# A change to a kernel

A Trainium2 kernel in raw Bass. Each change is traced through the code before it is run; then its result is given, and at the end why.

## The inputs

From the reference program:

~~~python
kernel_name = 'mk_xattn_ffn_d1_seqx_r8_43a415'
~~~

The reference program's inputs, by name, type and shape:

~~~text
x: float32 [128, 64, 128]
ctx_1024: float32 [128, 64, 128]
L0_xattn_Wq: float32 [128, 128]
L0_xattn_bq: float32 [128]
L0_xattn_Wk: float32 [128, 128]
L0_xattn_bk: float32 [128]
L0_xattn_Wv: float32 [128, 128]
L0_xattn_bv: float32 [128]
L0_xattn_Wo: float32 [128, 128]
L0_xattn_bo: float32 [128]
L0_ffn_Wr: float32 [8, 128]
L0_ffn_br: float32 [8]
L0_ffn_W1: float32 [8, 512, 128]
L0_ffn_b1: float32 [8, 512]
L0_ffn_W2: float32 [8, 128, 512]
L0_ffn_b2: float32 [8, 128]
~~~

## The kernel

This version passes the check below. Parts that the changes do not touch are left out, as marked.

~~~python
import concourse.bass as bass
from concourse import mybir
from contextlib import ExitStack
import numpy as np
P = 128
D = 128
SEQ = 64
BATCH = 128
TOK = BATCH * SEQ
NT = TOK // P
GT = 4
NG = NT // GT
GW = GT * P
H = 16
DK = D // H
HP = H // 2
E = 8
F = 512
FC = F // P
CAP = TOK + P
NB = TOK // P + E
PADS = NB - TOK // P
ROWS = E * CAP + PADS * P
KR = 4
RW = 2 * D + 4
ID = 2 * D
EPS = 1e-5
SCALE = float(1.0 / np.sqrt(np.float32(DK)))
C_ID, C_TRI, C_ONE, C_OB, C_JM, C_PREF, C_BASE, C_LIM, C_BLK, C_EPS, C_END = np.cumsum(
# ... lines 30 to 53 left out
        self.it, self.r, self.ring = it, r, ring
        self.n = it * ring + r
    def back(self, k):
        q, r = divmod(self.r - k, self.ring)
        return Step(self.it + q if q else self.it, r, self.ring)
def need(eng, sem, value):
    if not isinstance(value, int) or value > 0:
        eng.wait_ge(sem, value)
def steps(eng, first, last, ring, body, peel=0, tail=0):
    lo = -(-max(first, peel) // ring)
    hi = (last - tail) // ring
    for n in range(first, lo * ring):
        body(Step(n // ring, n % ring, ring))
    if hi - lo > 1:
        with eng.Fori(lo, hi) as it:
            for r in range(ring):
                body(Step(it, r, ring))
    else:
        hi = lo
    for n in range(hi * ring, last):
        body(Step(n // ring, n % ring, ring))
def build(nc, x, ctxT, wq, wk, wv, wo, bq, bk, bv, bo, wr, br, w1, b1, w2, b2, con, pad, ids, out):
    f32, i32 = mybir.dt.float32, mybir.dt.int32
    ALU, ACT, AX = mybir.AluOpType, mybir.ActivationFunctionType, mybir.AxisListType
    x_v = x.rearrange("(t p) d -> p t d", p=P)
    rows = nc.dram_tensor("rows", (ROWS, RW), f32).ap()
    ctx = ExitStack()
    with ctx:
        def sb(name, *shape, dt=f32):
            return ctx.enter_context(nc.sbuf_tensor(name, list(shape), dt))
        def sem(name):
            return ctx.enter_context(nc.semaphore(name))
        def sems(name, n):
            return [sem(f"{name}{i}") for i in range(n)]
        X = sb("X", P, NT, D)
        BIG = sb("BIG", P, 3 * TOK)
        QT = BIG[:, 0:TOK]
        KT = BIG[:, TOK:2 * TOK]
        V = BIG[:, 2 * TOK:3 * TOK]
        C = sb("C", P, C_END)
        ident, tri, ones = C[:, C_ID:C_ID + P], C[:, C_TRI:C_TRI + P], C[:, C_ONE:C_ONE + P]
        WQ, WK, WV, WO = (sb(n, P, D) for n in ("WQ", "WK", "WV", "WO"))
        BV, BO = sb("BV", P, D), sb("BO", P, D)
        BQK = sb("BQK", P, 2)
        WR, BR = sb("WR", P, E), sb("BR", P, E)
        STAT = sb("STAT", P, GT, 6)
        MS = sb("MS", P, 4, GT)
        MV = sb("MV", P, 2, 2, GT)
        SD = sb("SD", P, 2, GT)
        RSTD = sb("RSTD", P, GT)
        QS = sb("QS", P, KR, P)
        KJ = sb("KJ", P, KR, 2, 4, SEQ)
        KM = sb("KM", P, KR, 2, H, SEQ)
        SB = sb("SB", P, 2, H * SEQ)
        MX = sb("MX", P, 2, H)
        PT = sb("PT", P, 2, HP, P)
        XN = SB[:].rearrange("p r (t d) -> p (r t) d", d=D)[:, 0:2 * GT, :].rearrange("p (r t) d -> p r t d", r=2)
        XNT = SB[:, 1, :].rearrange("p (r w) -> p r w", r=2)
        CT = PT[:, 0].rearrange("p (r a) d -> p r (a d)", r=2)
        VP = sb("VP", P, 2, 2, HP, 32)
        RD = sb("RD", P, P)
        OT = sb("OT", P, 2, P)
        def big(at, *shape):
            n = int(np.prod(shape))
            v = BIG[:, at:at + n]
            if len(shape) == 2:
                v = v.rearrange("p (a b) -> p a b", a=shape[0])
            if len(shape) == 3:
                v = v.rearrange("p (a b c) -> p a b c", a=shape[0], b=shape[1])
            return v, at + n
        at = 0
        RG, at = big(at, 2, GT, RW)
        X1T, at = big(at, 2, GW)
        LG, at = big(at, GT, E)
        TOP, at = big(at, GT)
        HOT, at = big(at, 2, GT, E)
        PREF, at = big(at, GT, E)
        BASE, at = big(at, GT + 1, E)
        POS, at = big(at, GT, E)
        DEST, at = big(at, GT)
        PADR, at = big(at, RW)
        CMP, at = big(at, NB * E)
        TE, at = big(at, 6, E)
        TB, at = big(at, 4, NB)
        W2, at = big(at, E, FC, D)
        B1, at = big(at, E, FC)
        B2, at = big(at, E, D)
        W1, at = big(at, 4, F)
        RT, at = big(at, 4, RW)
        XT, at = big(at, 2, P)
        HT, at = big(at, 2, F)
        YO, at = big(at, 4, D)
        assert at <= 3 * TOK
        IDS = sb("IDS", P, NT, dt=i32)
        DESTI = sb("DESTI", P, 2, GT, dt=i32)
        TABI = sb("TABI", 1, 2, NB, dt=i32)
        CNTI = sb("CNTI", 1, E, dt=i32)
        PS = ctx.enter_context(nc.psum_tensor("PS", [P, 8 * 512], f32))
        def bank(k, n=1):
            return PS[:, 512 * k:512 * (k + n)]
        con_in, con2_in, w2_in = sem("con_in"), sem("con2_in"), sem("w2_in")
        x_in, ct_in = sems("x_in", 2), sems("ct_in", 2)
        stat_done, mv_done, sd_done, rstd_done, xn_done = (sem(n) for n in ("stat_done", "mv_done", "sd_done", "rstd_done", "xn_done"))
# ... lines 157 to 161 left out
        qs_in, km_in = sems("qs_in", KR), sems("km_in", KR)
        kj_done, vp_done = sem("kj_done"), sem("vp_done")
        s_done, mx_done, sub_done, exp_done = (sem(n) for n in ("s_done", "mx_done", "sub_done", "exp_done"))
        pt_done, pt_ready, od_done, rd_done, ot_ready = (sem(n) for n in ("pt_done", "pt_ready", "od_done", "rd_done", "ot_ready"))
        wo_done, x1_done = sem("wo_done"), sem("x1_done")
        half_done, gap_done, half2, gap2 = (sem(n) for n in ("half_done", "gap_done", "half2", "gap2"))
        stat2, mv2, sd2, rstd2, xn2 = (sem(n) for n in ("stat2", "mv2", "sd2", "rstd2", "xn2"))
        x1c_done, id_done, xt2_done, x1t_ready = (sem(n) for n in ("x1c_done", "id_done", "xt2_done", "x1t_ready"))
        lg_done, lg_ready, top_done, eq_done, pref_done, best_done, hot_done = (
            sem(n) for n in ("lg_done", "lg_ready", "top_done", "eq_done", "pref_done", "best_done", "hot_done"))
        rank_done, base_step, pos_done, posm_done, dest_done, desti_done = (
            sem(n) for n in ("rank_done", "base_step", "pos_done", "posm_done", "dest_done", "desti_done"))
        base_carry = sem("base_carry")
        routed, sent = sems("routed", 2), sem("sent")
        padr_in, pads_out, pad_out = sem("padr_in"), sem("pads_out"), sem("pad_out")
        cnt_ready, tab_step, tab_ready = sem("cnt_ready"), sem("tab_step"), sem("tab_ready")
        rt_in, w1_in, y_out = sems("rt_in", 4), sems("w1_in", 4), sems("y_out", 4)
        bx_done, bxt_ready, h_done, hb_done, h_ready = (sem(n) for n in ("bx_done", "bxt_ready", "h_done", "hb_done", "h_ready"))
# ... lines 180 to 182 left out
        def _(sp):
            for dst, src in ((C[:], con), (WQ[:], wq), (WK[:], wk), (WV[:], wv), (BQK[:, 0:1], bq),
                             (BQK[:, 1:2], bk), (WO[:], wo), (BV[:], bv), (BO[:], bo), (WR[:], wr),
                             (BR[:], br), (IDS[:], ids)):
                sp.dma_start(dst, src).then_inc(con_in, 16)
            def load_group(s):
                def go(before):
                    if before:
                        sp.wait_ge(stat_done, s.n - 1)
                    sp.dma_start(X[:, bass.ds(s.n * GT, GT), :], x_v[:, bass.ds(s.n * GT, GT), :]).then_inc(x_in[s.r], 16)
                    if before:
                        sp.wait_ge(v_done, s.n - 1)
                        sp.wait_ge(k_done, s.n - 1)
                    sp.dma_start(CT[:, s.r, :], ctxT[:, bass.ds(s.n * GW, GW)]).then_inc(ct_in[s.r], 16)
                go(not isinstance(s.n, int) or s.n >= 2)
            steps(sp, 0, NG, 2, load_group, peel=2)
            sp.wait_ge(q_kept, NG)
            sp.wait_ge(zeroed, 2)
            def spread(s):
                need(sp, s_done, s.n - KR + 1)
                sp.dma_start(QS[:, s.r, :], QT[:, bass.ds(s.n * P, P)]).then_inc(qs_in[s.r], 16)
                sp.wait_ge(kj_done, s.n + 1)
                for g in range(4):
                    r = slice(32 * g, 32 * g + 32)
                    sp.dma_start(KM[r, s.r, :, 4 * g:4 * g + 4, :], KJ[r, s.r]).then_inc(km_in[s.r], 16)
            steps(sp, 0, NT, KR, spread, peel=4)
            sp.wait_ge(vp_done, NT)
            for r in range(KR):
                sp.wait_ge(qs_in[r], 16 * (NT // KR))
            sp.dma_start(PADR[:], pad).then_inc(padr_in, 16)
            sp.dma_start(W2[:], w2).then_inc(w2_in, 16)
            sp.dma_start(B1[:], b1).then_inc(w2_in, 16)
            sp.dma_start(B2[:], b2).then_inc(w2_in, 16)
            sp.wait_ge(padr_in, 16)
            for k in range(PADS):
                sp.dma_start(rows[E * CAP + k * P:E * CAP + (k + 1) * P, :], PADR[:]).then_inc(pads_out, 16)
            sp.wait_ge(cnt_ready, 1)
            for e in range(E):
                end = sp.value_load(CNTI[0:1, e:e + 1], min_val=0, max_val=ROWS - P)
                sp.dma_start(rows[bass.ds(end, P), :], PADR[:]).then_inc(pads_out, 16)
            sp.wait_ge(tab_ready, 1)
            sp.wait_ge(pads_out, 16 * (PADS + E))
            for r in range(2):
                sp.wait_ge(routed[r], 16 * GT * (NG // 2))
            def load_block(s):
                row = sp.value_load(TABI[0:1, 0, bass.ds(s.n, 1)], min_val=0, max_val=ROWS - P)
                ex = sp.value_load(TABI[0:1, 1, bass.ds(s.n, 1)], min_val=0, max_val=E - 1)
                need(sp, h_done, s.n - 3)
                sp.dma_start(W1[:, s.r, :], w1[:, bass.ds(ex * F, F)]).then_inc(w1_in[s.r], 16)
                need(sp, y_out[s.r], 16 * s.it)
                sp.dma_start(RT[:, s.r, :], rows[bass.ds(row, P), :]).then_inc(rt_in[s.r], 16)
            steps(sp, 0, NB, 4, load_block, peel=4)
        @block.gpsimd
        def _(pool):
# ... lines 237 to 267 left out
            def route(s):
                need(pool, routed[s.r], 16 * GT * s.it)
                nc.gpsimd.tensor_copy(RG[:, s.r, :, ID:ID + 1].bitcast(i32), IDS[:, bass.ds(s.n * GT, GT)].unsqueeze(2)).then_inc(id_done, 1)
                pool.wait_ge(id_done, s.n + 1)
                pool.wait_ge(desti_done, s.n + 1)
                pool.wait_ge(x1c_done, s.n + 1)
                pool.sem_inc(sent, 1)
                for t in range(GT):
                    nc.gpsimd.indirect_dma_start(
                        out=rows, out_offset=bass.IndirectOffsetOnAxis(ap=DESTI[:, s.r, t:t + 1], axis=0),
                        in_=RG[:, s.r, t, :], in_offset=None, bounds_check=last_row, oob_is_err=False).then_inc(routed[s.r], 16)
            pool.wait_ge(x1_done, NT)
            for r in range(KR):
                pool.wait_ge(qs_in[r], 16 * (NT // KR))
            steps(pool, 0, NG, 2, route, peel=2)
            def home(s):
                pool.wait_ge(yo_ready, s.n + 1)
                pool.sem_inc(sent, 1)
                nc.gpsimd.indirect_dma_start(
                    out=out, out_offset=bass.IndirectOffsetOnAxis(ap=RT[:, s.r, ID:ID + 1].bitcast(i32), axis=0),
                    in_=YO[:, s.r, :], in_offset=None, bounds_check=last_token, oob_is_err=False).then_inc(y_out[s.r], 16)
            steps(pool, 0, NB, 4, home)
            for r in range(4):
                pool.wait_ge(y_out[r], 16 * (NB // 4))
        @block.scalar
        def _(act):
            act.wait_ge(con_in, 16 * 12)
            def root(s, mv, sd, rstd):
                need(act, rstd, s.n - 1)
                act.wait_ge(mv, s.n + 1)
                nc.scalar.activation(SD[:, s.r, :], MV[:, s.r, 1, :], ACT.Sqrt, bias=C[:, C_EPS:C_EPS + 1]).then_inc(sd, 1)
            def keep(t):
                whole = not isinstance(t.n, int)
                if whole or t.n < NG:
                    root(t, mv_done, sd_done, rstd_done)
# ... lines 303 to 327 left out
            for r in range(KR):
                act.wait_ge(qs_in[r], 16 * (NT // KR))
            def stage3(t):
                whole = not isinstance(t.n, int)
                if whole or t.n < NG:
                    root(t, mv2, sd2, rstd2)
                if not whole and t.n < 1:
                    return
                s = t.back(1)
                need(act, routed[s.r], 16 * GT * s.it)
                nc.scalar.copy(RG[:, s.r, :, D:2 * D], X[:, bass.ds(s.n * GT, GT), :]).then_inc(x1c_done, 1)
                act.wait_ge(xt2_done, s.n + 1)
                need(act, lg_done, s.n - 1)
                nc.scalar.copy(X1T[:, s.r, :], bank(s.r)).then_inc(x1t_ready, 1)
            steps(act, 0, NG + 1, 2, stage3, peel=4, tail=1)
            def ffn(s):
                if not (isinstance(s.n, int) and s.n >= NB):
                    act.wait_ge(bx_done, s.n + 1)
# ... lines 346 to 349 left out
                b = s.back(1)
                act.wait_ge(hb_done, b.n + 1)
                nc.scalar.activation(HT[:, b.r % 2, :], HT[:, b.r % 2, :], ACT.Relu).then_inc(h_ready, 1)
            act.wait_ge(lg_done, NG)
            steps(act, 0, NB + 1, 4, ffn, peel=4, tail=1)
        @block.vector
        def _(dve):
            dve.wait_ge(con_in, 16 * 12)
            dve.wait_ge(bo_mm, 1)
            nc.vector.tensor_tensor(BO[:], bank(0)[:, 0:D], BO[:], ALU.add).then_inc(bo_ready, 1)
            def moments(src, s, stat, half, gap, mv, done):
                n = s.n
                need(dve, half, n)
                need(dve, mv, n)
                for t in range(GT):
                    last = nc.vector.bn_stats(STAT[:, t, :], src(t))
                last.then_inc(stat, 1)
                dve.wait_ge(stat, n + 1)
                m0, m1, v0, v1 = (STAT[:, :, k] for k in (1, 4, 2, 5))
                nc.vector.tensor_tensor(MS[:, 0, :], m0, m1, ALU.add)
                nc.vector.tensor_tensor(MS[:, 1, :], v0, v1, ALU.add)
                nc.vector.tensor_tensor(MS[:, 2, :], m0, m1, ALU.subtract).then_inc(half, 1)
                dve.wait_ge(half, n + 1)
                need(dve, done, n - 1)
                nc.vector.tensor_scalar(MV[:, s.r, 0, :], MS[:, 0, :], 0.5, None, ALU.mult)
                nc.vector.scalar_tensor_tensor(MS[:, 3, :], MS[:, 2, :], 0.25, MS[:, 2, :], ALU.mult, ALU.mult).then_inc(gap, 1)
                dve.wait_ge(gap, n + 1)
                nc.vector.scalar_tensor_tensor(MV[:, s.r, 1, :], MS[:, 1, :], 1.0 / D, MS[:, 3, :], ALU.mult, ALU.add).then_inc(mv, 1)
            def normalise(src, dst, s, sd, rstd, done):
                n = s.n
                need(dve, done, n)
                dve.wait_ge(sd, n + 1)
                nc.vector.reciprocal(RSTD[:], SD[:, s.r, :]).then_inc(rstd, 1)
                dve.wait_ge(rstd, n + 1)
                for t in range(GT):
                    last = nc.vector.tensor_scalar(dst(t), src(t), MV[:, s.r, 0, t:t + 1], RSTD[:, t:t + 1], ALU.subtract, ALU.mult)
                last.then_inc(done, 1)
            def stage1(s):
                whole = not isinstance(s.n, int)
                if whole or s.n < NG:
                    dve.wait_ge(x_in[s.r], 16 * (s.it + 1))
                    xg = X[:, bass.ds(s.n * GT, GT), :]
                    moments(lambda t: xg[:, t, :], s, stat_done, half_done, gap_done, mv_done, xn_done)
                if whole or 1 <= s.n < NG + 1:
# ... lines 394 to 396 left out
                    normalise(lambda t: xb[:, t, :], lambda t: XN[:, b.r, t, :], b, sd_done, rstd_done, xn_done)
# ... lines 398 to 431 left out
            dve.wait_ge(vp_done, NT)
            dve.wait_ge(x1_done, NT)
            nc.vector.tensor_copy(BASE[:, 0, :], C[:, C_BASE:C_BASE + E]).then_inc(base_carry, 1)
            def stage3(s):
                whole = not isinstance(s.n, int)
                if whole or s.n < NG:
                    xg = X[:, bass.ds(s.n * GT, GT), :]
                    moments(lambda t: xg[:, t, :], s, stat2, half2, gap2, mv2, xn2)
                if whole or 1 <= s.n < NG + 1:
                    b = s.back(1)
                    need(dve, routed[b.r], 16 * GT * b.it)
                    xb = X[:, bass.ds(b.n * GT, GT), :]
                    normalise(lambda t: xb[:, t, :], lambda t: RG[:, b.r, t, 0:D], b, sd2, rstd2, xn2)
                if not whole and s.n < 2:
                    return
                b = s.back(2)
                bank_b = bank(2 + b.r)
                need(dve, dest_done, b.n)
                need(dve, desti_done, b.n)
                dve.wait_ge(lg_done, b.n + 1)
                nc.vector.tensor_tensor(LG[:], bank_b[:, 0:GT * E].rearrange("p (t e) -> p t e", e=E),
                                        BR[:].unsqueeze(1).to_broadcast([P, GT, E]), ALU.add).then_inc(lg_ready, 1)
                dve.wait_ge(lg_ready, b.n + 1)
                nc.vector.tensor_reduce(TOP[:], LG[:], axis=AX.X, op=ALU.max).then_inc(top_done, 1)
                dve.wait_ge(top_done, b.n + 1)
                nc.vector.tensor_tensor(PREF[:], LG[:], TOP[:].unsqueeze(2).to_broadcast([P, GT, E]), ALU.is_ge).then_inc(eq_done, 1)
                dve.wait_ge(eq_done, b.n + 1)
                nc.vector.tensor_tensor(LG[:], PREF[:], C[:, C_PREF:C_PREF + E].unsqueeze(1).to_broadcast([P, GT, E]), ALU.mult).then_inc(pref_done, 1)
                dve.wait_ge(pref_done, b.n + 1)
                nc.vector.tensor_reduce(TOP[:], LG[:], axis=AX.X, op=ALU.max).then_inc(best_done, 1)
                dve.wait_ge(best_done, b.n + 1)
                need(dve, rank_done, b.n - 1)
                nc.vector.tensor_tensor(HOT[:, b.r], LG[:], TOP[:].unsqueeze(2).to_broadcast([P, GT, E]), ALU.is_ge).then_inc(hot_done, 1)
                dve.wait_ge(hot_done, b.n + 1)
                dve.wait_ge(rank_done, b.n + 1)
                dve.wait_ge(base_carry, b.n + 1)
                bk = bank(4 + b.r)
                for t in range(GT):
                    nc.vector.tensor_tensor(BASE[:, t + 1, :], BASE[:, t, :], bk[:, 32 + t * E:32 + t * E + E], ALU.add).then_inc(base_step, 1)
                    dve.wait_ge(base_step, b.n * GT + t + 1)
                nc.vector.tensor_tensor(POS[:], bk[:, 0:32].rearrange("p (t e) -> p t e", e=E), BASE[:, 0:GT, :], ALU.add).then_inc(pos_done, 1)
                dve.wait_ge(pos_done, b.n + 1)
                nc.vector.tensor_copy(BASE[:, 0, :], BASE[:, GT, :]).then_inc(base_carry, 1)
                nc.vector.tensor_tensor(LG[:], POS[:], HOT[:, b.r], ALU.mult).then_inc(posm_done, 1)
                dve.wait_ge(posm_done, b.n + 1)
                nc.vector.tensor_reduce(DEST[:], LG[:], axis=AX.X, op=ALU.add).then_inc(dest_done, 1)
                dve.wait_ge(dest_done, b.n + 1)
                need(dve, routed[b.r], 16 * GT * b.it)
                nc.vector.tensor_copy(DESTI[:, b.r, :], DEST[:]).then_inc(desti_done, 1)
            steps(dve, 0, NG + 2, 2, stage3, peel=4, tail=2)
            dve.wait_ge(base_carry, NG + 1)
            nc.vector.tensor_copy(CNTI[:], BASE[0:1, 0, :]).then_inc(cnt_ready, 1)
            made = [0]
            def link(ins):
                made[0] += 1
                ins.then_inc(tab_step, 1)
                dve.wait_ge(tab_step, made[0])
            def row(k):
                return TE[0:1, k, :]
            link(nc.vector.tensor_tensor(row(0), BASE[0:1, 0, :], C[0:1, C_BASE:C_BASE + E], ALU.subtract))
# ... lines 492 to 514 left out
            def ffn(s):
# ... lines 516 to 524 left out
                if whole or s.n >= 1:
# ... lines 526 to 531 left out
                    dve.wait_ge(yx_done, b.n + 1)
                    nc.vector.tensor_tensor(YO[:, b.r, :], YO[:, b.r, :], RT[:, b.r, D:2 * D], ALU.add).then_inc(yo_ready, 1)
            steps(dve, 0, NB + 1, 4, ffn, peel=4, tail=1)
        @block.tensor
        def _(pe):
# ... lines 537 to 603 left out
            pe.wait_ge(sub_done, NT)
            pe.wait_ge(x1_done, NT)
            pe.wait_ge(pt_ready, NT)
            def stage3(s):
                whole = not isinstance(s.n, int)
                if whole or s.n < NG:
                    pe.wait_ge(xn2, s.n + 1)
                    need(pe, x1t_ready, s.n - 1)
                    for t in range(GT):
                        last = nc.tensor.transpose(bank(s.r)[:, t * P:(t + 1) * P], RG[:, s.r, t, 0:D], ident)
                    last.then_inc(xt2_done, 1)
                if whole or s.n >= 1:
                    b = s.back(1)
                    pe.wait_ge(hot_done, b.n + 1)
                    need(pe, pos_done, b.n - 1)
                    hot = HOT[:, b.r].rearrange("p t e -> p (t e)")
                    nc.tensor.matmul(bank(4 + b.r)[:, 0:32], tri, hot, start=True, stop=True)
                    nc.tensor.matmul(bank(4 + b.r)[:, 32:64], ones, hot, start=True, stop=True).then_inc(rank_done, 1)
                if whole or s.n < NG:
                    pe.wait_ge(x1t_ready, s.n + 1)
                    need(pe, lg_ready, s.n - 1)
                    for t in range(GT):
                        last = nc.tensor.matmul(bank(2 + s.r)[:, t * E:(t + 1) * E], X1T[:, s.r, t * P:(t + 1) * P], WR[:], start=True, stop=True)
                    last.then_inc(lg_done, 1)
            steps(pe, 0, NG + 1, 2, stage3, peel=4, tail=1)
            pe.wait_ge(w2_in, 48)
            pe.wait_ge(tab_ready, 1)
            def transpose_rows(s):
                whole = not isinstance(s.n, int)
                pe.wait_ge(rt_in[s.r], 16 * (s.it + 1))
                need(pe, bxt_ready, s.n - 1)
                nc.tensor.transpose(bank(s.r % 2)[:, 0:P], RT[:, s.r, 0:D], ident).then_inc(bx_done, 1)
            def ffn(s):
# ... lines 637 to 639 left out
                if whole or 1 <= s.n < NB + 1:
                    b = s.back(1)
                    pe.wait_ge(bxt_ready, b.n + 1)
                    pe.wait_ge(w1_in[b.r], 16 * (b.it + 1))
                    need(pe, hb_done, b.n - 1)
                    for c in range(FC):
                        last = nc.tensor.matmul(bank(2 + b.r % 2)[:, c * P:(c + 1) * P], W1[:, b.r, c * P:(c + 1) * P],
                                                XT[:, b.r % 2, :], start=True, stop=True)
                    last.then_inc(h_done, 1)
                if whole or s.n >= 2:
                    b = s.back(2)
# ... lines 651 to 653 left out
                    for c in range(FC):
                        w = W2[:, bass.ds(ex, 1), c, :].rearrange("p a d -> p (a d)")
                        last = nc.tensor.matmul(bank(4 + b.r % 2)[:, 0:D], HT[:, b.r % 2, c * P:(c + 1) * P], w,
                                                start=c == 0, stop=c == FC - 1)
                    last.then_inc(y_done, 1)
            steps(pe, 0, NB + 2, 4, ffn, peel=4, tail=2)
def kernel(x, ctx_1024, L0_xattn_Wq, L0_xattn_bq, L0_xattn_Wk, L0_xattn_bk, L0_xattn_Wv, L0_xattn_bv,
# ... lines 661 to 683 left out
    args = [nc.dram_tensor("in_" + k, a.shape, mybir.dt.from_np(a.dtype), kind="ExternalInput").ap()
            for k, a in arrays.items()]
    out = nc.dram_tensor("out", (TOK, D), mybir.dt.float32, kind="ExternalOutput").ap()
# ... lines 687 to 690 left out
~~~

## The check

Each version is built for the chip and then run in the instruction-level simulator with its race detector on. The run must end, and the outputs must be finite and agree with the reference within bounds. A version can fail by a data race, a semaphore race, a deadlock, NaN or inf, wrong values, a read of memory that it has not written, or a refusal by the build. The simulator fills memory that was never written with NaN and refuses most reads of bytes that still belong to an earlier tile.

## Change 1, to the kernel above

~~~diff
--- before.py
+++ after.py
@@ -22,6 +22,9 @@
 PADS = NB - TOK // P
 ROWS = E * CAP + PADS * P
 KR = 4
+ST = 4 * GT
+NS = NT // ST
+RR = 8
 RW = 2 * D + 4
 ID = 2 * D
 EPS = 1e-5
@@ -122,30 +125,36 @@
                 v = v.rearrange("p (a b c) -> p a b c", a=shape[0], b=shape[1])
             return v, at + n
         at = 0
-        RG, at = big(at, 2, GT, RW)
-        X1T, at = big(at, 2, GW)
-        LG, at = big(at, GT, E)
-        TOP, at = big(at, GT)
-        HOT, at = big(at, 2, GT, E)
-        PREF, at = big(at, GT, E)
-        BASE, at = big(at, GT + 1, E)
-        POS, at = big(at, GT, E)
-        DEST, at = big(at, GT)
+        RG, at = big(at, NT, RW)
+        X1T, at = big(at, ST * P)
+        STAT2, at = big(at, ST, 6)
+        MS2, at = big(at, 4, ST)
+        MV2, at = big(at, 1, 2, ST)
+        SD2, at = big(at, 1, ST)
+        RSTD2, at = big(at, ST)
+        LG, at = big(at, ST, E)
+        TOP, at = big(at, ST)
+        HOT, at = big(at, ST + 1, E)
+        PREF, at = big(at, ST, E)
+        BASE, at = big(at, E)
+        POS, at = big(at, ST + 1, E)
+        DEST, at = big(at, ST)
         PADR, at = big(at, RW)
         CMP, at = big(at, NB * E)
         TE, at = big(at, 6, E)
         TB, at = big(at, 4, NB)
-        W2, at = big(at, E, FC, D)
         B1, at = big(at, E, FC)
         B2, at = big(at, E, D)
-        W1, at = big(at, 4, F)
-        RT, at = big(at, 4, RW)
+        RT, at = big(at, RR, RW)
         XT, at = big(at, 2, P)
-        HT, at = big(at, 2, F)
-        YO, at = big(at, 4, D)
+        km = KM[:].rearrange("p r b h k -> p (r b h k)")
+        W2 = km[:, E * F:2 * E * F].rearrange("p (e c d) -> p e c d", e=E, c=FC)
+        HT = SB[:, 0, :].rearrange("p (r f) -> p r f", r=2)
+        YO = SB[:, 1, :].rearrange("p (r d) -> p r d", r=RR)
+        W1S = PT[:].rearrange("p r a b -> p (r a b)").rearrange("p (r f) -> p r f", r=4)
         assert at <= 3 * TOK
         IDS = sb("IDS", P, NT, dt=i32)
-        DESTI = sb("DESTI", P, 2, GT, dt=i32)
+        DESTI = sb("DESTI", P, 2, ST, dt=i32)
         TABI = sb("TABI", 1, 2, NB, dt=i32)
         CNTI = sb("CNTI", 1, E, dt=i32)
         PS = ctx.enter_context(nc.psum_tensor("PS", [P, 8 * 512], f32))
@@ -169,13 +178,14 @@
         x1c_done, id_done, xt2_done, x1t_ready = (sem(n) for n in ("x1c_done", "id_done", "xt2_done", "x1t_ready"))
         lg_done, lg_ready, top_done, eq_done, pref_done, best_done, hot_done = (
             sem(n) for n in ("lg_done", "lg_ready", "top_done", "eq_done", "pref_done", "best_done", "hot_done"))
-        rank_done, base_step, pos_done, posm_done, dest_done, desti_done = (
+        rank_done, base_first, pos_done, posm_done, dest_done, desti_done = (
             sem(n) for n in ("rank_done", "base_step", "pos_done", "posm_done", "dest_done", "desti_done"))
         base_carry = sem("base_carry")
-        routed, sent = sems("routed", 2), sem("sent")
+        routed, sent = sem("routed"), sem("sent")
         padr_in, pads_out, pad_out = sem("padr_in"), sem("pads_out"), sem("pad_out")
         cnt_ready, tab_step, tab_ready = sem("cnt_ready"), sem("tab_step"), sem("tab_ready")
-        rt_in, w1_in, y_out = sems("rt_in", 4), sems("w1_in", 4), sems("y_out", 4)
+        rt_in, w1_in, y_out = sems("rt_in", RR), sems("w1_in", 4), sems("y_out", RR)
+        w1_all = sem("w1_all")
         bx_done, bxt_ready, h_done, hb_done, h_ready = (sem(n) for n in ("bx_done", "bxt_ready", "h_done", "hb_done", "h_ready"))
         y_done, yx_done, yo_ready = sem("y_done"), sem("yx_done"), sem("yo_ready")
         block = ctx.enter_context(nc.Block())
@@ -206,32 +216,38 @@
                     r = slice(32 * g, 32 * g + 32)
                     sp.dma_start(KM[r, s.r, :, 4 * g:4 * g + 4, :], KJ[r, s.r]).then_inc(km_in[s.r], 16)
             steps(sp, 0, NT, KR, spread, peel=4)
+            sp.wait_ge(s_done, NT)
+            sp.dma_start(km[:, 0:E * F], w1).then_inc(w1_all, 16)
+            sp.dma_start(W2, w2).then_inc(w2_in, 16)
             sp.wait_ge(vp_done, NT)
             for r in range(KR):
                 sp.wait_ge(qs_in[r], 16 * (NT // KR))
             sp.dma_start(PADR[:], pad).then_inc(padr_in, 16)
-            sp.dma_start(W2[:], w2).then_inc(w2_in, 16)
             sp.dma_start(B1[:], b1).then_inc(w2_in, 16)
             sp.dma_start(B2[:], b2).then_inc(w2_in, 16)
             sp.wait_ge(padr_in, 16)
             for k in range(PADS):
                 sp.dma_start(rows[E * CAP + k * P:E * CAP + (k + 1) * P, :], PADR[:]).then_inc(pads_out, 16)
             sp.wait_ge(cnt_ready, 1)
-            for e in range(E):
+            for e in range(E // 2):
                 end = sp.value_load(CNTI[0:1, e:e + 1], min_val=0, max_val=ROWS - P)
                 sp.dma_start(rows[bass.ds(end, P), :], PADR[:]).then_inc(pads_out, 16)
             sp.wait_ge(tab_ready, 1)
+            sp.wait_ge(w1_all, 16)
             sp.wait_ge(pads_out, 16 * (PADS + E))
-            for r in range(2):
-                sp.wait_ge(routed[r], 16 * GT * (NG // 2))
+            sp.wait_ge(routed, 16 * NT)
             def load_block(s):
-                row = sp.value_load(TABI[0:1, 0, bass.ds(s.n, 1)], min_val=0, max_val=ROWS - P)
-                ex = sp.value_load(TABI[0:1, 1, bass.ds(s.n, 1)], min_val=0, max_val=E - 1)
-                need(sp, h_done, s.n - 3)
-                sp.dma_start(W1[:, s.r, :], w1[:, bass.ds(ex * F, F)]).then_inc(w1_in[s.r], 16)
-                need(sp, y_out[s.r], 16 * s.it)
-                sp.dma_start(RT[:, s.r, :], rows[bass.ds(row, P), :]).then_inc(rt_in[s.r], 16)
-            steps(sp, 0, NB, 4, load_block, peel=4)
+                whole = not isinstance(s.n, int)
+                if whole or s.n < NB:
+                    row = sp.value_load(TABI[0:1, 0, bass.ds(s.n, 1)], min_val=0, max_val=ROWS - P)
+                    need(sp, y_out[s.r], 16 * s.it)
+                    sp.dma_start(RT[:, s.r, :], rows[bass.ds(row, P), :]).then_inc(rt_in[s.r], 16)
+                if whole or s.n >= 3:
+                    b = s.back(3)
+                    ex = sp.value_load(TABI[0:1, 1, bass.ds(b.n, 1)], min_val=0, max_val=E - 1)
+                    need(sp, h_done, b.n - 3)
+                    sp.dma_start(W1S[:, b.r % 4, :], km[:, bass.ds(ex * F, F)]).then_inc(w1_in[b.r % 4], 16)
+            steps(sp, 0, NB + 3, RR, load_block, peel=RR, tail=3)
         @block.gpsimd
         def _(pool):
             nc.gpsimd.memset(KM[:], 0.0).then_inc(zeroed, 1)
@@ -265,41 +281,45 @@
                     last.then_inc(vp_done, 1)
             steps(pool, 0, NT + 3, KR, masks, peel=8, tail=3)
             last_row, last_token = pool.to_reg(ROWS - 1), pool.to_reg(TOK - 1)
+            pool.wait_ge(x1_done, NT)
+            for r in range(KR):
+                pool.wait_ge(qs_in[r], 16 * (NT // KR))
+            nc.gpsimd.tensor_copy(RG[:, :, ID:ID + 1].bitcast(i32), IDS[:].unsqueeze(2)).then_inc(id_done, 1)
+            pool.wait_ge(id_done, 1)
             def route(s):
-                need(pool, routed[s.r], 16 * GT * s.it)
-                nc.gpsimd.tensor_copy(RG[:, s.r, :, ID:ID + 1].bitcast(i32), IDS[:, bass.ds(s.n * GT, GT)].unsqueeze(2)).then_inc(id_done, 1)
-                pool.wait_ge(id_done, s.n + 1)
+                need(pool, routed, 16 * ST * (s.n - 1))
+                pool.wait_ge(dest_done, s.n + 1)
+                nc.gpsimd.tensor_copy(DESTI[:, s.r, :], DEST[:]).then_inc(desti_done, 1)
                 pool.wait_ge(desti_done, s.n + 1)
                 pool.wait_ge(x1c_done, s.n + 1)
                 pool.sem_inc(sent, 1)
-                for t in range(GT):
+                for t in range(ST):
+                    at = s.n * ST + t
                     nc.gpsimd.indirect_dma_start(
                         out=rows, out_offset=bass.IndirectOffsetOnAxis(ap=DESTI[:, s.r, t:t + 1], axis=0),
-                        in_=RG[:, s.r, t, :], in_offset=None, bounds_check=last_row, oob_is_err=False).then_inc(routed[s.r], 16)
-            pool.wait_ge(x1_done, NT)
-            for r in range(KR):
-                pool.wait_ge(qs_in[r], 16 * (NT // KR))
-            steps(pool, 0, NG, 2, route, peel=2)
+                        in_=RG[:, bass.ds(at, 1), :].rearrange("p a w -> p (a w)"), in_offset=None,
+                        bounds_check=last_row, oob_is_err=False).then_inc(routed, 16)
+            steps(pool, 0, NS, 2, route, peel=2)
             def home(s):
                 pool.wait_ge(yo_ready, s.n + 1)
                 pool.sem_inc(sent, 1)
                 nc.gpsimd.indirect_dma_start(
                     out=out, out_offset=bass.IndirectOffsetOnAxis(ap=RT[:, s.r, ID:ID + 1].bitcast(i32), axis=0),
                     in_=YO[:, s.r, :], in_offset=None, bounds_check=last_token, oob_is_err=False).then_inc(y_out[s.r], 16)
-            steps(pool, 0, NB, 4, home)
-            for r in range(4):
-                pool.wait_ge(y_out[r], 16 * (NB // 4))
+            steps(pool, 0, NB, RR, home)
+            for r in range(RR):
+                pool.wait_ge(y_out[r], 16 * (NB // RR))
         @block.scalar
         def _(act):
             act.wait_ge(con_in, 16 * 12)
-            def root(s, mv, sd, rstd):
-                need(act, rstd, s.n - 1)
+            def root(s, dst, src, mv, sd, rstd):
+                need(act, rstd, s.n + 1 - s.ring)
                 act.wait_ge(mv, s.n + 1)
-                nc.scalar.activation(SD[:, s.r, :], MV[:, s.r, 1, :], ACT.Sqrt, bias=C[:, C_EPS:C_EPS + 1]).then_inc(sd, 1)
+                nc.scalar.activation(dst[:, s.r, :], src[:, s.r, 1, :], ACT.Sqrt, bias=C[:, C_EPS:C_EPS + 1]).then_inc(sd, 1)
             def keep(t):
                 whole = not isinstance(t.n, int)
                 if whole or t.n < NG:
-                    root(t, mv_done, sd_done, rstd_done)
+                    root(t, SD, MV, mv_done, sd_done, rstd_done)
                 if not whole and t.n < 1:
                     return
                 s = t.back(1)
@@ -327,19 +347,14 @@
             act.wait_ge(x1_done, NT)
             for r in range(KR):
                 act.wait_ge(qs_in[r], 16 * (NT // KR))
-            def stage3(t):
-                whole = not isinstance(t.n, int)
-                if whole or t.n < NG:
-                    root(t, mv2, sd2, rstd2)
-                if not whole and t.n < 1:
-                    return
-                s = t.back(1)
-                need(act, routed[s.r], 16 * GT * s.it)
-                nc.scalar.copy(RG[:, s.r, :, D:2 * D], X[:, bass.ds(s.n * GT, GT), :]).then_inc(x1c_done, 1)
-                act.wait_ge(xt2_done, s.n + 1)
-                need(act, lg_done, s.n - 1)
-                nc.scalar.copy(X1T[:, s.r, :], bank(s.r)).then_inc(x1t_ready, 1)
-            steps(act, 0, NG + 1, 2, stage3, peel=4, tail=1)
+            def stage3(s):
+                root(s, SD2, MV2, mv2, sd2, rstd2)
+                nc.scalar.copy(RG[:, bass.ds(s.n * ST, ST), D:2 * D], X[:, bass.ds(s.n * ST, ST), :]).then_inc(x1c_done, 1)
+                need(act, lg_done, s.n)
+                for j in range(4):
+                    act.wait_ge(xt2_done, s.n * 4 + j + 1)
+                    nc.scalar.copy(X1T[:, j * GW:(j + 1) * GW], bank(j)).then_inc(x1t_ready, 1)
+            steps(act, 0, NS, 1, stage3, peel=1)
             def ffn(s):
                 if not (isinstance(s.n, int) and s.n >= NB):
                     act.wait_ge(bx_done, s.n + 1)
@@ -350,51 +365,58 @@
                 b = s.back(1)
                 act.wait_ge(hb_done, b.n + 1)
                 nc.scalar.activation(HT[:, b.r % 2, :], HT[:, b.r % 2, :], ACT.Relu).then_inc(h_ready, 1)
-            act.wait_ge(lg_done, NG)
+            act.wait_ge(padr_in, 16)
+            act.wait_ge(cnt_ready, 1)
+            for e in range(E // 2, E):
+                end = act.value_load(CNTI[0:1, e:e + 1], min_val=0, max_val=ROWS - P)
+                act.dma_start(rows[bass.ds(end, P), :], PADR[:]).then_inc(pads_out, 16)
+            act.wait_ge(lg_done, NS)
             steps(act, 0, NB + 1, 4, ffn, peel=4, tail=1)
         @block.vector
         def _(dve):
             dve.wait_ge(con_in, 16 * 12)
             dve.wait_ge(bo_mm, 1)
             nc.vector.tensor_tensor(BO[:], bank(0)[:, 0:D], BO[:], ALU.add).then_inc(bo_ready, 1)
-            def moments(src, s, stat, half, gap, mv, done):
+            def moments(src, s, tiles, bufs, stat, half, gap, mv, done):
                 n = s.n
+                st, ms, mvs, _ = bufs
                 need(dve, half, n)
                 need(dve, mv, n)
-                for t in range(GT):
-                    last = nc.vector.bn_stats(STAT[:, t, :], src(t))
+                for t in range(tiles):
+                    last = nc.vector.bn_stats(st[:, t, :], src(t))
                 last.then_inc(stat, 1)
                 dve.wait_ge(stat, n + 1)
-                m0, m1, v0, v1 = (STAT[:, :, k] for k in (1, 4, 2, 5))
-                nc.vector.tensor_tensor(MS[:, 0, :], m0, m1, ALU.add)
-                nc.vector.tensor_tensor(MS[:, 1, :], v0, v1, ALU.add)
-                nc.vector.tensor_tensor(MS[:, 2, :], m0, m1, ALU.subtract).then_inc(half, 1)
+                m0, m1, v0, v1 = (st[:, :, k] for k in (1, 4, 2, 5))
+                nc.vector.tensor_tensor(ms[:, 0, :], m0, m1, ALU.add)
+                nc.vector.tensor_tensor(ms[:, 1, :], v0, v1, ALU.add)
+                nc.vector.tensor_tensor(ms[:, 2, :], m0, m1, ALU.subtract).then_inc(half, 1)
                 dve.wait_ge(half, n + 1)
-                need(dve, done, n - 1)
-                nc.vector.tensor_scalar(MV[:, s.r, 0, :], MS[:, 0, :], 0.5, None, ALU.mult)
-                nc.vector.scalar_tensor_tensor(MS[:, 3, :], MS[:, 2, :], 0.25, MS[:, 2, :], ALU.mult, ALU.mult).then_inc(gap, 1)
+                need(dve, done, n + 1 - s.ring)
+                nc.vector.tensor_scalar(mvs[:, s.r, 0, :], ms[:, 0, :], 0.5, None, ALU.mult)
+                nc.vector.scalar_tensor_tensor(ms[:, 3, :], ms[:, 2, :], 0.25, ms[:, 2, :], ALU.mult, ALU.mult).then_inc(gap, 1)
                 dve.wait_ge(gap, n + 1)
-                nc.vector.scalar_tensor_tensor(MV[:, s.r, 1, :], MS[:, 1, :], 1.0 / D, MS[:, 3, :], ALU.mult, ALU.add).then_inc(mv, 1)
-            def normalise(src, dst, s, sd, rstd, done):
+                nc.vector.scalar_tensor_tensor(mvs[:, s.r, 1, :], ms[:, 1, :], 1.0 / D, ms[:, 3, :], ALU.mult, ALU.add).then_inc(mv, 1)
+            def normalise(src, dst, s, tiles, bufs, root, sd, rstd, done):
                 n = s.n
+                _, _, mvs, inv = bufs
                 need(dve, done, n)
                 dve.wait_ge(sd, n + 1)
-                nc.vector.reciprocal(RSTD[:], SD[:, s.r, :]).then_inc(rstd, 1)
+                nc.vector.reciprocal(inv[:], root[:, s.r, :]).then_inc(rstd, 1)
                 dve.wait_ge(rstd, n + 1)
-                for t in range(GT):
-                    last = nc.vector.tensor_scalar(dst(t), src(t), MV[:, s.r, 0, t:t + 1], RSTD[:, t:t + 1], ALU.subtract, ALU.mult)
+                for t in range(tiles):
+                    last = nc.vector.tensor_scalar(dst(t), src(t), mvs[:, s.r, 0, t:t + 1], inv[:, t:t + 1], ALU.subtract, ALU.mult)
                 last.then_inc(done, 1)
             def stage1(s):
                 whole = not isinstance(s.n, int)
                 if whole or s.n < NG:
                     dve.wait_ge(x_in[s.r], 16 * (s.it + 1))
                     xg = X[:, bass.ds(s.n * GT, GT), :]
-                    moments(lambda t: xg[:, t, :], s, stat_done, half_done, gap_done, mv_done, xn_done)
+                    moments(lambda t: xg[:, t, :], s, GT, (STAT, MS, MV, RSTD), stat_done, half_done, gap_done, mv_done, xn_done)
                 if whole or 1 <= s.n < NG + 1:
                     b = s.back(1)
                     need(dve, xt_done, b.n - 1)
                     xb = X[:, bass.ds(b.n * GT, GT), :]
-                    normalise(lambda t: xb[:, t, :], lambda t: XN[:, b.r, t, :], b, sd_done, rstd_done, xn_done)
+                    normalise(lambda t: xb[:, t, :], lambda t: XN[:, b.r, t, :], b, GT, (STAT, MS, MV, RSTD), SD, sd_done, rstd_done, xn_done)
                 if not whole and s.n < 2:
                     return
                 b = s.back(2)
@@ -431,56 +453,50 @@
                 dve.wait_ge(qs_in[r], 16 * (NT // KR))
             dve.wait_ge(vp_done, NT)
             dve.wait_ge(x1_done, NT)
-            nc.vector.tensor_copy(BASE[:, 0, :], C[:, C_BASE:C_BASE + E]).then_inc(base_carry, 1)
+            nc.vector.memset(HOT[:, ST, :], 0.0).then_inc(base_first, 1)
+            nc.vector.tensor_copy(BASE[:], C[:, C_BASE:C_BASE + E]).then_inc(base_carry, 1)
             def stage3(s):
                 whole = not isinstance(s.n, int)
-                if whole or s.n < NG:
-                    xg = X[:, bass.ds(s.n * GT, GT), :]
-                    moments(lambda t: xg[:, t, :], s, stat2, half2, gap2, mv2, xn2)
-                if whole or 1 <= s.n < NG + 1:
-                    b = s.back(1)
-                    need(dve, routed[b.r], 16 * GT * b.it)
-                    xb = X[:, bass.ds(b.n * GT, GT), :]
-                    normalise(lambda t: xb[:, t, :], lambda t: RG[:, b.r, t, 0:D], b, sd2, rstd2, xn2)
-                if not whole and s.n < 2:
-                    return
-                b = s.back(2)
-                bank_b = bank(2 + b.r)
-                need(dve, dest_done, b.n)
-                need(dve, desti_done, b.n)
-                dve.wait_ge(lg_done, b.n + 1)
-                nc.vector.tensor_tensor(LG[:], bank_b[:, 0:GT * E].rearrange("p (t e) -> p t e", e=E),
-                                        BR[:].unsqueeze(1).to_broadcast([P, GT, E]), ALU.add).then_inc(lg_ready, 1)
-                dve.wait_ge(lg_ready, b.n + 1)
-                nc.vector.tensor_reduce(TOP[:], LG[:], axis=AX.X, op=ALU.max).then_inc(top_done, 1)
-                dve.wait_ge(top_done, b.n + 1)
-                nc.vector.tensor_tensor(PREF[:], LG[:], TOP[:].unsqueeze(2).to_broadcast([P, GT, E]), ALU.is_ge).then_inc(eq_done, 1)
-                dve.wait_ge(eq_done, b.n + 1)
-                nc.vector.tensor_tensor(LG[:], PREF[:], C[:, C_PREF:C_PREF + E].unsqueeze(1).to_broadcast([P, GT, E]), ALU.mult).then_inc(pref_done, 1)
-                dve.wait_ge(pref_done, b.n + 1)
-                nc.vector.tensor_reduce(TOP[:], LG[:], axis=AX.X, op=ALU.max).then_inc(best_done, 1)
-                dve.wait_ge(best_done, b.n + 1)
-                need(dve, rank_done, b.n - 1)
-                nc.vector.tensor_tensor(HOT[:, b.r], LG[:], TOP[:].unsqueeze(2).to_broadcast([P, GT, E]), ALU.is_ge).then_inc(hot_done, 1)
-                dve.wait_ge(hot_done, b.n + 1)
-                dve.wait_ge(rank_done, b.n + 1)
-                dve.wait_ge(base_carry, b.n + 1)
-                bk = bank(4 + b.r)
-                for t in range(GT):
-                    nc.vector.tensor_tensor(BASE[:, t + 1, :], BASE[:, t, :], bk[:, 32 + t * E:32 + t * E + E], ALU.add).then_inc(base_step, 1)
-                    dve.wait_ge(base_step, b.n * GT + t + 1)
-                nc.vector.tensor_tensor(POS[:], bk[:, 0:32].rearrange("p (t e) -> p t e", e=E), BASE[:, 0:GT, :], ALU.add).then_inc(pos_done, 1)
-                dve.wait_ge(pos_done, b.n + 1)
-                nc.vector.tensor_copy(BASE[:, 0, :], BASE[:, GT, :]).then_inc(base_carry, 1)
-                nc.vector.tensor_tensor(LG[:], POS[:], HOT[:, b.r], ALU.mult).then_inc(posm_done, 1)
-                dve.wait_ge(posm_done, b.n + 1)
-                nc.vector.tensor_reduce(DEST[:], LG[:], axis=AX.X, op=ALU.add).then_inc(dest_done, 1)
-                dve.wait_ge(dest_done, b.n + 1)
-                need(dve, routed[b.r], 16 * GT * b.it)
-                nc.vector.tensor_copy(DESTI[:, b.r, :], DEST[:]).then_inc(desti_done, 1)
-            steps(dve, 0, NG + 2, 2, stage3, peel=4, tail=2)
-            dve.wait_ge(base_carry, NG + 1)
-            nc.vector.tensor_copy(CNTI[:], BASE[0:1, 0, :]).then_inc(cnt_ready, 1)
+                bufs = (STAT2, MS2, MV2, RSTD2)
+                if whole or s.n < NS:
+                    xg = X[:, bass.ds(s.n * ST, ST), :]
+                    moments(lambda t: xg[:, t, :], s, ST, bufs, stat2, half2, gap2, mv2, xn2)
+                b = s.back(1)
+                if whole or s.n >= 1:
+                    need(dve, dest_done, b.n)
+                    need(dve, desti_done, b.n)
+                    dve.wait_ge(lg_done, b.n + 1)
+                    nc.vector.tensor_tensor(LG[:], bank(5)[:, 0:ST * E].rearrange("p (t e) -> p t e", e=E),
+                                            BR[:].unsqueeze(1).to_broadcast([P, ST, E]), ALU.add).then_inc(lg_ready, 1)
+                    dve.wait_ge(lg_ready, b.n + 1)
+                    nc.vector.tensor_reduce(TOP[:], LG[:], axis=AX.X, op=ALU.max).then_inc(top_done, 1)
+                    dve.wait_ge(top_done, b.n + 1)
+                    nc.vector.tensor_tensor(PREF[:], LG[:], TOP[:].unsqueeze(2).to_broadcast([P, ST, E]), ALU.is_ge).then_inc(eq_done, 1)
+                    dve.wait_ge(eq_done, b.n + 1)
+                    nc.vector.tensor_tensor(LG[:], PREF[:], C[:, C_PREF:C_PREF + E].unsqueeze(1).to_broadcast([P, ST, E]), ALU.mult).then_inc(pref_done, 1)
+                    dve.wait_ge(pref_done, b.n + 1)
+                    nc.vector.tensor_reduce(TOP[:], LG[:], axis=AX.X, op=ALU.max).then_inc(best_done, 1)
+                    dve.wait_ge(best_done, b.n + 1)
+                    need(dve, rank_done, b.n)
+                    nc.vector.tensor_tensor(HOT[:, 0:ST, :], LG[:], TOP[:].unsqueeze(2).to_broadcast([P, ST, E]), ALU.is_ge).then_inc(hot_done, 1)
+                if whole or s.n < NS:
+                    xg = X[:, bass.ds(s.n * ST, ST), :]
+                    rg = RG[:, bass.ds(s.n * ST, ST), :]
+                    normalise(lambda t: xg[:, t, :], lambda t: rg[:, t, 0:D], s, ST, bufs, SD2, sd2, rstd2, xn2)
+                if whole or s.n >= 1:
+                    dve.wait_ge(rank_done, b.n + 1)
+                    dve.wait_ge(base_carry, b.n + 1)
+                    dve.wait_ge(hot_done, b.n + 1)
+                    nc.vector.tensor_tensor(POS[:], bank(4)[:, 0:(ST + 1) * E].rearrange("p (t e) -> p t e", e=E),
+                                            BASE[:].unsqueeze(1).to_broadcast([P, ST + 1, E]), ALU.add).then_inc(pos_done, 1)
+                    dve.wait_ge(pos_done, b.n + 1)
+                    nc.vector.tensor_copy(BASE[:], POS[:, ST, :]).then_inc(base_carry, 1)
+                    nc.vector.tensor_tensor(LG[:], POS[:, 0:ST, :], HOT[:, 0:ST, :], ALU.mult).then_inc(posm_done, 1)
+                    dve.wait_ge(posm_done, b.n + 1)
+                    nc.vector.tensor_reduce(DEST[:], LG[:], axis=AX.X, op=ALU.add).then_inc(dest_done, 1)
+            steps(dve, 0, NS + 1, 1, stage3, peel=1, tail=1)
+            dve.wait_ge(base_carry, NS + 1)
+            nc.vector.tensor_copy(CNTI[:], BASE[0:1, :]).then_inc(cnt_ready, 1)
             made = [0]
             def link(ins):
                 made[0] += 1
@@ -488,7 +504,7 @@
                 dve.wait_ge(tab_step, made[0])
             def row(k):
                 return TE[0:1, k, :]
-            link(nc.vector.tensor_tensor(row(0), BASE[0:1, 0, :], C[0:1, C_BASE:C_BASE + E], ALU.subtract))
+            link(nc.vector.tensor_tensor(row(0), BASE[0:1, :], C[0:1, C_BASE:C_BASE + E], ALU.subtract))
             cm = CMP[0:1, 0:E * NT].rearrange("p (e m) -> p e m", e=E)
             link(nc.vector.tensor_tensor(cm, row(0).unsqueeze(2).to_broadcast([1, E, NT]),
                                          C[0:1, C_LIM:C_LIM + NT].unsqueeze(1).to_broadcast([1, E, NT]), ALU.is_gt))
@@ -531,7 +547,7 @@
                                             B2[:, bass.ds(exb, 1), :].rearrange("p a c -> p (a c)"), ALU.add).then_inc(yx_done, 1)
                     dve.wait_ge(yx_done, b.n + 1)
                     nc.vector.tensor_tensor(YO[:, b.r, :], YO[:, b.r, :], RT[:, b.r, D:2 * D], ALU.add).then_inc(yo_ready, 1)
-            steps(dve, 0, NB + 1, 4, ffn, peel=4, tail=1)
+            steps(dve, 0, NB + 1, RR, ffn, peel=RR, tail=1)
         @block.tensor
         def _(pe):
             pe.wait_ge(con_in, 16 * 12)
@@ -604,28 +620,33 @@
             pe.wait_ge(sub_done, NT)
             pe.wait_ge(x1_done, NT)
             pe.wait_ge(pt_ready, NT)
+            pe.wait_ge(base_first, 1)
             def stage3(s):
                 whole = not isinstance(s.n, int)
-                if whole or s.n < NG:
-                    pe.wait_ge(xn2, s.n + 1)
-                    need(pe, x1t_ready, s.n - 1)
-                    for t in range(GT):
-                        last = nc.tensor.transpose(bank(s.r)[:, t * P:(t + 1) * P], RG[:, s.r, t, 0:D], ident)
-                    last.then_inc(xt2_done, 1)
                 if whole or s.n >= 1:
                     b = s.back(1)
                     pe.wait_ge(hot_done, b.n + 1)
-                    need(pe, pos_done, b.n - 1)
-                    hot = HOT[:, b.r].rearrange("p t e -> p (t e)")
-                    nc.tensor.matmul(bank(4 + b.r)[:, 0:32], tri, hot, start=True, stop=True)
-                    nc.tensor.matmul(bank(4 + b.r)[:, 32:64], ones, hot, start=True, stop=True).then_inc(rank_done, 1)
-                if whole or s.n < NG:
-                    pe.wait_ge(x1t_ready, s.n + 1)
-                    need(pe, lg_ready, s.n - 1)
-                    for t in range(GT):
-                        last = nc.tensor.matmul(bank(2 + s.r)[:, t * E:(t + 1) * E], X1T[:, s.r, t * P:(t + 1) * P], WR[:], start=True, stop=True)
+                    need(pe, pos_done, b.n)
+                    sums = bank(4)[:, 0:(ST + 1) * E]
+                    nc.tensor.matmul(sums, tri, HOT[:].rearrange("p t e -> p (t e)"), start=True, stop=False)
+                    for t in range(ST):
+                        last = nc.tensor.matmul(sums[:, (t + 1) * E:].rearrange("p (t e) -> p t e", e=E), ones,
+                                                HOT[:, t:t + 1, :].to_broadcast([P, ST - t, E]), start=False, stop=t == ST - 1)
+                    last.then_inc(rank_done, 1)
+                if whole or s.n < NS:
+                    pe.wait_ge(xn2, s.n + 1)
+                    for j in range(4):
+                        need(pe, x1t_ready, s.n * 4 - 3 + j)
+                        for t in range(GT):
+                            last = nc.tensor.transpose(bank(j)[:, t * P:(t + 1) * P], RG[:, bass.ds(s.n * ST + j * GT + t, 1), 0:D].rearrange("p a d -> p (a d)"), ident)
+                        last.then_inc(xt2_done, 1)
+                    need(pe, lg_ready, s.n)
+                    for t in range(ST):
+                        if t % GT == 0:
+                            pe.wait_ge(x1t_ready, s.n * 4 + t // GT + 1)
+                        last = nc.tensor.matmul(bank(5)[:, t * E:(t + 1) * E], X1T[:, t * P:(t + 1) * P], WR[:], start=True, stop=True)
                     last.then_inc(lg_done, 1)
-            steps(pe, 0, NG + 1, 2, stage3, peel=4, tail=1)
+            steps(pe, 0, NS + 1, 1, stage3, peel=1, tail=1)
             pe.wait_ge(w2_in, 48)
             pe.wait_ge(tab_ready, 1)
             def transpose_rows(s):
@@ -640,10 +661,10 @@
                 if whole or 1 <= s.n < NB + 1:
                     b = s.back(1)
                     pe.wait_ge(bxt_ready, b.n + 1)
-                    pe.wait_ge(w1_in[b.r], 16 * (b.it + 1))
+                    pe.wait_ge(w1_in[b.r % 4], 16 * (2 * b.it + b.r // 4 + 1))
                     need(pe, hb_done, b.n - 1)
                     for c in range(FC):
-                        last = nc.tensor.matmul(bank(2 + b.r % 2)[:, c * P:(c + 1) * P], W1[:, b.r, c * P:(c + 1) * P],
+                        last = nc.tensor.matmul(bank(2 + b.r % 2)[:, c * P:(c + 1) * P], W1S[:, b.r % 4, c * P:(c + 1) * P],
                                                 XT[:, b.r % 2, :], start=True, stop=True)
                     last.then_inc(h_done, 1)
                 if whole or s.n >= 2:
@@ -656,7 +677,7 @@
                         last = nc.tensor.matmul(bank(4 + b.r % 2)[:, 0:D], HT[:, b.r % 2, c * P:(c + 1) * P], w,
                                                 start=c == 0, stop=c == FC - 1)
                     last.then_inc(y_done, 1)
-            steps(pe, 0, NB + 2, 4, ffn, peel=4, tail=2)
+            steps(pe, 0, NB + 2, RR, ffn, peel=RR, tail=2)
 def kernel(x, ctx_1024, L0_xattn_Wq, L0_xattn_bq, L0_xattn_Wk, L0_xattn_bk, L0_xattn_Wv, L0_xattn_bv,
            L0_xattn_Wo, L0_xattn_bo, L0_ffn_Wr, L0_ffn_br, L0_ffn_W1, L0_ffn_b1, L0_ffn_W2, L0_ffn_b2):
     import concourse.bacc as bacc
~~~

### Trace

1. The hunks in order.
   - Constants: ST=16, NS=4, RR=8.
   - BIG layout: RG holds all 64 tiles, the second-norm and routing buffers grow, BASE is one row, RT has 8 slots. W1/W2 go into KM, HT/YO into SB, W1S into PT. DESTI is [P,2,16].
   - Semaphores: `routed` becomes one semaphore, `rt_in`/`y_out` have 8, `w1_all` is new, `base_step` becomes `base_first`.
   - SP: whole W1 and W2 load after `s_done`, half the tail pads, RT ring of 8, W1S copied three blocks behind.
   - Pool: ids copied once, DEST cast to DESTI on Pool, 16 scatters per group.
   - ACT: `root` takes buffers, stage3 has ring 1 over banks 0-3, four tail pads.
   - DVE: parametrised norm, stage3 over 4 groups, prefix in bank 4, logits in bank 5.
   - PE: prefix by accumulation, new order, ffn rings of 8.

2. Space and aliases.
   - In floats: RG 16640, X1T to 18688, STAT2..RSTD2 to 18912, LG..DEST to 19480, PADR 19740, CMP 20316, TE 20364, TB 20652, B1/B2 21708, RT 23788, XT 24044. The limit is 3*8192 = 24576, so the assert holds.
   - KM is 4*2*16*64 = 8192 = 2*4096. SB rows are 1024 = 2*512 = 8*128. PT is 2*8*128 = 2048 = 4*512. All the rearranges fit.

3. Are the aliased bytes free? BIG now reaches into V (from 16384).
   - SP waits `vp_done, NT` before PADR, B1 and B2. DVE waits vp_done and x1_done. Pool and ACT wait `x1_done, NT`.
   - KM is overwritten after `sp.wait_ge(s_done, NT)`, the semaphore that already guards QS reuse.
   - W1S over PT follows the wait on `routed`, which lies behind x1_done.
   - The attention bodies are left out; the printed waits cover these reuses.
   - RG columns 257..259 are read by the scatters without being written as RG, but those bytes held QT, KT or V.

4. Prefix sums. The `tri` matmul writes 17*8 = 136 columns with start=True.
   - t=0 adds ones@HOT[0] to columns 8..135, 16 groups, matching `ST - t`. t=15 adds to 128..135, one group.
   - HOT[16] is zero, memset behind `base_first`, which PE waits for. Group 16 is therefore the running total, and POS[:,16] is the next BASE.
   - The written bits of all 136 columns are set by the first matmul, so the later ones accumulate, as the Trainium skill's PSUM page describes. The values hold.

5. Stage3 handshake, ring 1: DVE and PE take n=0, then Fori 1..3, then 4.
   - PE n=0: xn2>=1, transposes to banks 0..3, x1t_ready 1..4, logits, lg_done=1.
   - DVE n=1: moments, lg_done>=1, HOT, hot_done=1, normalise 1, then rank_done>=1.
   - PE n=1: hot_done>=1, ranks, xn2>=2, transposes waiting x1t_ready>=1+j, then lg_ready>=1.
   - ACT n=1: `need(act, lg_done, s.n)` protects X1T, and rstd2>=1 protects SD2.
   - DVE n=4: only block 3, lg_done>=4. base_carry ends at 5 = NS+1.
   - No cycle appears, and banks 4 and 5 have rank/pos and lg guards.

6. FFN rings. SP load_block runs 0..7, Fori 1..8, then 72..74.
   - RT of n waits y_out[r]>=16*it, which is block n-8.
   - W1S of b waits h_done>=b-3, so block b-4 has finished. PE waits 16*(2*it + r//4 + 1) on w1_in[r%4]: block 0 gives 16, block 4 gives 32, block 71 (it=8, r=7) gives 16*18 = 288. That is 18 uses of each slot.
   - RT n needs home of n-8, whose W1 was issued at step n-5. No deadlock is visible. The left-out ffn lines on ACT and DVE are not judged.

7. Pads. SP sends 8+4 and ACT 4, all on pads_out. SP waits for the full 16*16 = 256, so only the complete set meets it. ACT waits padr_in and cnt_ready before its four.

8. `routed`. The removed code had `sems("routed", 2)` and waited `need(pool, routed[s.r], 16 * GT * s.it)`. Before group 2 the slot-0 semaphore could receive only group 0's increments, so its wait meant exactly group 0.
   - The new code increments one `routed` from every scatter and has `need(pool, routed, 16 * ST * (s.n - 1))`.
   - The steps call gives lo=1, hi=2, so all four groups are unrolled.
   - n=0: no wait; 16 scatters, 256 due. n=1: value 0, no wait; 16 more, 512 due. n=2: wait >=256, then tensor_copy into DESTI[:,0]. n=3: wait >=512 while up to 768 are due.

9. Can the n=2 wait be met by something other than group 0? Between groups 0 and 1 Pool waits dest_done>=2, desti_done>=2 and x1c_done>=2, then bumps `sent`.
   - dest_done=2 comes from DVE, which needs desti_done>=1, a Pool copy made before group 0's scatters. None of these waits observes a scatter completing.
   - So 32 scatters may be in flight, and 256 can be reached by part of group 0 plus part of group 1.
   - The Trainium skill's DMA page says that DMAs through one engine or queue are not ordered in completion, nothing orders the 16 engines, and two in-flight DMAs sharing a semaphore can pass a wait early; one semaphore per in-flight slot is its advice.

10. Is this harmless through another line? The wait is the only guard for DESTI[:, s.r], which the scatters read as offsets, and group 1's increments are unordered with it. The final `sp.wait_ge(routed, 16 * NT)` = 1024 is the full total and sound, but comes too late. Actual time between groups makes group 0 finish first in practice, so values would probably be right; the ordering is not established.

11. Operands. Pool casts SBUF to SBUF, with no PSUM access. The broadcast moving operand is [P,16-t,8] with step 0. Size-1 rearranges match the earlier W2 form. No refusal is visible.

12. Weighing: layout, aliases, prefix values and handshakes close. What stays open is the merged `routed`, whose waits at groups 2 and 3 can be met by different groups' increments. It precedes any wrong value. The expectation is a semaphore race report there; the doubt is whether scatters on one Pool queue are treated as ordered.

Verdict before the run: it fails with a semaphore race (chance of passing: 35 in 100).

### Result

The version was refused by the build.

~~~text
AssertionError: a register-held lhsT / LDWEIGHTS address is not supported with float32 operands
  line 551, in build: @block.tensor
  line 649, in _: steps(pe, 0, NS + 1, 1, stage3, peel=1, tail=1)
  line 73, in steps: body(Step(it, r, ring))
  line 641, in stage3: last = nc.tensor.transpose(bank(j)[:, t * P:(t + 1) * P], RG[:, bass.ds(s.n * ST + j * GT + t, 1), 0:D].rearrange("p a d -> p (a d)"), ident)
~~~

## Trying a fix

The message says a float32 `lhsT` address may not sit in a register. The call at line 641 is the PE transpose, whose data operand `RG[:, bass.ds(s.n * ST + j * GT + t, 1), 0:D]` is the stationary one. Line 649 calls `steps` with first 0, last 5, ring 1, `peel=1`, `tail=1`, so `lo` is 1 and `hi` is 4: block 0 is plain Python, and blocks 1 to 3 run under `Fori`. Line 73 is the body call in that loop, where `s.n` is a register value. The replaced `RG[:, s.r, t, 0:D]` had a constant slot; the change to 64 tiles in `RG` set the fault off. A repair must make the tile number constant on PE. Peeling PE's blocks does this and keeps the layout. The printed FFN `lhsT` operands use ring slots, and `W2` is the moving operand.

~~~diff
--- before.py
+++ after.py
@@ -647,5 +647,5 @@
                         last = nc.tensor.matmul(bank(5)[:, t * E:(t + 1) * E], X1T[:, t * P:(t + 1) * P], WR[:], start=True, stop=True)
                     last.then_inc(lg_done, 1)
-            steps(pe, 0, NS + 1, 1, stage3, peel=1, tail=1)
+            steps(pe, 0, NS + 1, 1, stage3, peel=NS, tail=1)
             pe.wait_ge(w2_in, 48)
             pe.wait_ge(tab_ready, 1)
~~~

With `peel=NS`, `lo` and `hi` are both 4, so PE emits blocks 0 to 4 with integer `s.n` and every transpose address is constant. The waits and increments keep their values and order, so the handshake with the other engines' loops is unchanged. The main risk is hidden behind the refusal: the single `routed` semaphore, where 512 increments may be due at the wait for 256. A semaphore race there remains more likely than a pass. Chance of passing: 36 in 100.

The patched version failed with a semaphore race.

~~~text
SemaphoreRace: Pool (I-1226) waits for semaphore $172 routed >= 256, which can be met by Pool (I-1188) (incremented it to 16), Pool (I-1189) (incremented it to 32), Pool (I-1190) (incremented it to 48), Pool (I-1191) (incremented it to 64), Pool (I-1192) (incremented it to 80), Pool (I-1193) (incremented it to 96), Pool (I-1194) (incremented it to 112), Pool (I-1195) (incremented it to 128), Pool (I-1196) (incremented it to 144), Pool (I-1197) (incremented it to 160), Pool (I-1198) (incremented it to 176), Pool (I-1199) (incremented it to 192), Pool (I-1200) (incremented it to 208), Pool (I-1201) (incremented it to 224), Pool (I-1202) (incremented it to 240), Pool (I-1203) (incremented it to 256) and also by Pool (I-1209) (incremented it to 272), Pool (I-1210) (incremented it to 288), Pool (I-1211) (incremented it to 304), Pool (I-1212) (incremented it to 320), Pool (I-1213) (incremented it to 336), Pool (I-1214) (incremented it to 352), Pool (I-1215) (incremented it to 368), Pool (I-1216) (incremented it to 384), Pool (I-1217) (incremented it to 400), Pool (I-1218) (incremented it t
~~~

### A second try, on top of the first

The refusal is gone, and the race it hid now shows, the one found in steps 8 to 10. Pool (I-1226) waits for `routed` >= 256 at block 2 of `route`. The scatters I-1188 to I-1203 are block 0's sixteen, raising the count from 16 to 256; I-1209 onwards are block 1's, from 272, and the message is cut among them. Block 1's waits observe no scatter's completion, so 32 scatters can be in flight, and increments of both blocks can make up 256 before block 0 has finished with `DESTI[:, 0, :]`. Merging the two `routed` semaphores set this off. A repair is one count per `DESTI` slot: `routed[s.r]`, awaited at `16 * ST * s.it`, with SP waiting for both totals. A full wait before each later block would also do, but would remove the overlap.

~~~diff
--- before.py
+++ after.py
@@ -182,5 +182,5 @@
             sem(n) for n in ("rank_done", "base_step", "pos_done", "posm_done", "dest_done", "desti_done"))
         base_carry = sem("base_carry")
-        routed, sent = sem("routed"), sem("sent")
+        routed, sent = sems("routed", 2), sem("sent")
         padr_in, pads_out, pad_out = sem("padr_in"), sem("pads_out"), sem("pad_out")
         cnt_ready, tab_step, tab_ready = sem("cnt_ready"), sem("tab_step"), sem("tab_ready")
@@ -236,5 +236,6 @@
             sp.wait_ge(w1_all, 16)
             sp.wait_ge(pads_out, 16 * (PADS + E))
-            sp.wait_ge(routed, 16 * NT)
+            for r in range(2):
+                sp.wait_ge(routed[r], 16 * ST * (NS // 2))
             def load_block(s):
                 whole = not isinstance(s.n, int)
@@ -288,5 +289,5 @@
             pool.wait_ge(id_done, 1)
             def route(s):
-                need(pool, routed, 16 * ST * (s.n - 1))
+                need(pool, routed[s.r], 16 * ST * s.it)
                 pool.wait_ge(dest_done, s.n + 1)
                 nc.gpsimd.tensor_copy(DESTI[:, s.r, :], DEST[:]).then_inc(desti_done, 1)
@@ -299,5 +300,5 @@
                         out=rows, out_offset=bass.IndirectOffsetOnAxis(ap=DESTI[:, s.r, t:t + 1], axis=0),
                         in_=RG[:, bass.ds(at, 1), :].rearrange("p a w -> p (a w)"), in_offset=None,
-                        bounds_check=last_row, oob_is_err=False).then_inc(routed, 16)
+                        bounds_check=last_row, oob_is_err=False).then_inc(routed[s.r], 16)
             steps(pool, 0, NS, 2, route, peel=2)
             def home(s):
~~~

At blocks 2 and 3 the slot's semaphore can hold only 256, all from the block two before, because the next scatters on it follow the wait. SP then waits for 512 on each, which is all 64 scatters. One semaphore is added. The other printed DMA semaphores are awaited per slot or for full totals, so the open risk is an alias or a count in the left-out FFN and attention lines. That makes a pass somewhat likelier than not. Chance of passing: 57 in 100.

The patched version passed the check.

The pass confirms both repairs together: with constant tile numbers the build accepts PE's transposes, and with two `routed` semaphores no race is reported; the patched version was not run on a chip. The patch cures both faults and adds no waits between blocks. It gives up PE's stage 3 loop and the merged semaphore. The first try asked too much of a repair: the operand's address on PE must be constant, not the tile number, so a copy of each tile into a fixed slot, as `W1S` has, would also keep the message's rule. The layout, the groups of 16 tiles and the rings of 8 stay.

## Why change 1 failed

The rule comes from the message: a float32 stationary operand may not have a register-held address. Before the change, the constant slot `s.r` kept the transpose within it.

The second fault has its own rule. Where a wait counts increments of DMAs, as here, an increment that it did not count is safe only when it is ordered after the wait or after the increments counted. One `routed` per slot gave that order before the change.

On a chip. The build refuses this version, so no program exists and nothing reaches a chip.

The trace in hindsight. Step 11 went wrong. It closed with "Size-1 rearranges match the earlier W2 form. No refusal is visible." The form does match, but the operand role does not: `w` from `W2` is the moving operand, while the `RG` slice is stationary. Step 5 had already counted "Fori 1..3" for PE, so a register in `s.n` was on the page. Joining that with `RG`'s float32 would have raised the question.

Steps 8 to 10 were right about the merged `routed`: once the refusal was cured, the check reported the race at the wait for 256, as they had reckoned. Step 12 was wrong to leave only that race open and to expect its report, since the build stopped before any race check. Its doubt about one Pool queue is settled as well: nothing is ordered across the engines.

To carry over. When a change turns a static slot index into one held in a register, such as one built from a `Fori` counter, check for each TensorE instruction which operand it is: by this message a float32 stationary operand may not have a register-held address, although the passing code takes the moving operand `W2` at `bass.ds(ex, 1)`, with `ex` set in lines left out.
